# A change to a kernel

A Trainium2 kernel in raw Bass. Each change is traced through the code before it is run; then its result is given, and at the end why.

## The inputs

From the reference program:

~~~python
kernel_name = 'mk_decoder_preln_d1_seqx_r4_5aa9d0'
~~~

The reference program's inputs, by name, type and shape:

~~~text
x: float32 [8, 100, 256]
ctx_1024: float32 [8, 361, 256]
L0_attn_Wq: float32 [256, 256]
L0_attn_bq: float32 [256]
L0_attn_Wk: float32 [256, 256]
L0_attn_bk: float32 [256]
L0_attn_Wv: float32 [256, 256]
L0_attn_bv: float32 [256]
L0_attn_Wo: float32 [256, 256]
L0_attn_bo: float32 [256]
L0_attn_token_positions: int32 [512]
L0_xattn_W: float32 [256, 256]
L0_xattn_b: float32 [256]
L0_ffn_Wg: float32 [256, 8]
L0_ffn_W1: float32 [8, 256, 512]
L0_ffn_W2: float32 [8, 512, 256]
~~~

## The kernel

This version passes the check below. Parts that the changes do not touch are left out, as marked.

~~~python
import concourse.bass as bass
from concourse import mybir
from concourse.alu_op_type import AluOpType as ALU
from contextlib import ExitStack
B, S, D = 8, 100, 256
ROW = D + 2
H, DK = 16, 16
M = 361
E, F = 8, 512
KC = D // 128
FC = F // 128
MC = [128, 128, M - 256]
CAP = B * S // E
EPS = 1e-5
QKW = 2 * D
STACK = 64 + 3 * DK
VW = DK + 1
ROUNDS = (CAP + 7) // 8
SLOT = 128
NT = (B * S + E * (SLOT - 1)) // SLOT
NL = (B * S + SLOT - 1) // SLOT
R16 = 0
RA, RB = 64, 72
RSP = 80
RTOT, RLOW = 144, 208
RCW = 272
def decoder_layer(nc, x, ctx_t, ctx_n, wqkv_t, wo_t, biases, rope, w_x, b_x, wg, w1, w2,
                  ident, causal, router_const, tie_order, before, steps, out):
    fp32, bf16, fp16 = mybir.dt.float32, mybir.dt.bfloat16, mybir.dt.float16
    ACT = mybir.ActivationFunctionType
    AX = mybir.AxisListType
    stack = ExitStack()
    with stack:
        def sb(name, shape, dt=fp32):
            return stack.enter_context(nc.sbuf_tensor(name, shape, dt))
        def pb(name, shape):
            return stack.enter_context(nc.psum_tensor(name, shape, fp32))
        def sem(name):
            return stack.enter_context(nc.semaphore(name))
        xs = sb("xs", [S, B, ROW])
# ... lines 41 to 43 left out
        bias = sb("bias", [S, 4 * D])
# ... lines 45 to 87 left out
        smax = sb("smax", [S, 4, 4])
        big = sb("big", [S, 2 * H * S])
        sm = big[:, 0:H * S].rearrange("p (i h s) -> p i h s", i=4, h=4)
# ... lines 91 to 157 left out
        def pair(width, dt=fp32):
            words = width * (1 if dt is fp32 else 2) // (1 if dt is fp32 else 4)
            tiles = []
            for _ in range(2):
                at = taken[0]
                taken[0] += words
                tiles.append(old_ctx[:, at:at + words] if dt is fp32 else old_ctx[:, at:at + words].bitcast(dt))
            return tiles
# ... lines 166 to 171 left out
        x_sorted = nc.dram_tensor("x_sorted", (NT * SLOT, D), fp32)[:]
        r_sorted = nc.dram_tensor("r_sorted", (NT * SLOT, ROW), fp32)[:]
        out_rows = out.rearrange("b s d -> (b s) d")
        scores = pb("scores", [128, 4, 512])
        bank = [scores[:, i, :] for i in range(4)] + [pb(f"bank{i}", [128, 512])[:] for i in range(4, 8)]
        ld = {n: sem("ld_" + n) for n in
              ("x0", "x", "ident", "wqkv", "rope", "bias", "mask", "wo", "wx", "ctx", "rc")}
# ... lines 179 to 185 left out
        z_ready, zT_made, zT_kept = sem("z_ready"), sem("zT_made"), sem("zT_kept")
        qk_made, v_made, v_kept = sem("qk_made"), sem("v_made"), sem("v_kept")
        rope_step, rope_made, qk_ready = sem("rope_step"), sem("rope_made"), sem("qk_ready")
        xb_ready = sem("xb_ready")
        hi_ready, lo_ready = sem("hi_ready"), sem("lo_ready")
        qkT_made, qkT_kept = sem("qkT_made"), sem("qkT_kept")
        v_step, v_ready = sem("v_step"), sem("v_ready")
        s_made, smax_made, sm_made, p_ready = sem("s_made"), sem("smax_made"), sem("sm_made"), sem("p_ready")
        pT_made, ph_kept, pT_kept, av_made = (sem(n) for n in ("pT_made", "ph_kept", "pT_kept", "av_made"))
        rec_made, o_ready = sem("rec_made"), sem("o_ready")
        oT_made, oT_kept = sem("oT_made"), sem("oT_kept")
        y_made, x1_ready = sem("y_made"), sem("x1_ready")
# ... lines 198 to 220 left out
        def pipeline(eng, last_lag, body):
            def at(i):
                return lambda lag: (i - lag) if 0 <= i - lag < B else None
            for i in range(last_lag + 1):
                body(at(i))
            with eng.Fori(last_lag + 1, B) as i:
                body(lambda lag: i - lag if lag else i)
            for i in range(B, B + last_lag):
                body(at(i))
        def tile_pipeline(eng, step, three_experts=lambda t: [None] * 3):
            def peeled(i, first_tile, e):
                a, b, c = [i - lag if 0 <= i - lag < NT else None for lag in range(3)]
                step(a, b, c, i % 2, [None if t is None else e[t - first_tile] for t in (b, c)])
# ... lines 234 to 243 left out
        def every_second(eng, s, tile, k, past=0):
            n = (16 * (tile // 2 + 1 - past)) if isinstance(tile, int) else (tile - k) * 8 + 16 * (1 - past)
            at_least(eng, s[k], n)
        def at_least(eng, s, value, most=None):
            if isinstance(value, int):
                if most is not None:
                    value = min(value, most)
                if value <= 0:
                    return
            eng.wait_ge(s, value)
        def inverse_deviation(pool, k, b, done):
            pool.wait_ge(mv_made[k], b + 1)
            nc.gpsimd.tensor_add(veps[k][:], mv[k][:, 1:2], eps[:]).then_inc(veps_made[k], 1)
            pool.wait_ge(veps_made[k], b + 1)
            at_least(pool, done, b)
            nc.gpsimd.tensor_tensor(rstd[k][:], veps[k][:], mhalf[:], ALU.pow).then_inc(rstd_made[k], 1)
        def first(b):
            return isinstance(b, int) and b == 0
        def pT_bank(g):
            return bank[5 - g % 2][0:S, 0:4 * S].rearrange("p (h s) -> p h s", h=4)
        def qkT_bank(k):
            return bank[5 - k].bitcast(fp16)[:, 0:H // 2 * S].rearrange("p (j s) -> p j s", j=H // 2)
        def head(n):
            return 2 * (n % (H // 2)) + n // (H // 2)
        block = stack.enter_context(nc.Block())
        @block.sync
        def _(sp):
            sp.dma_start(xs[:, 0, 0:D], x[0]).then_inc(ld["x0"], 16)
            sp.dma_start(idf[:], ident).then_inc(ld["ident"], 16)
            sp.dma_start(wqkv[:], wqkv_t).then_inc(ld["wqkv"], 16)
            sp.dma_start(bias[:], biases.partition_broadcast(S)).then_inc(ld["bias"], 16)
            sp.dma_start(rope_sb[:], rope).then_inc(ld["rope"], 16)
            sp.dma_start(caus, causal).then_inc(ld["mask"], 16)
            sp.dma_start(xs[:, 1:, 0:D], x[1:].rearrange("b s d -> s b d")).then_inc(ld["x"], 16)
            sp.dma_start(wo[:], wo_t).then_inc(ld["wo"], 16)
            sp.dma_start(wx[:], w_x).then_inc(ld["wx"], 16)
# ... lines 280 to 285 left out
            def weights(e):
                at_least(sp, w_low, 2 * e)
                sp.dma_start(w1_in[:], w1[:, bass.ds(e * KC, KC), :]).then_inc(w_in[0], 16)
                sp.dma_start(w2_in[:], w2[:, bass.ds(e * FC, FC), :]).then_inc(w_in[1], 16)
# ... lines 290 to 301 left out
            def load_x(t, k):
                at_least(sp, xT_made, t - 1)
                sp.dma_start(xg[k], x_sorted[bass.ds(t * SLOT, SLOT), :]).then_inc(xg_loaded[k], 16)
            def load_r(t, k):
                at_least(sp, out_ready, t - 1)
                sp.dma_start(rg[k], r_sorted[bass.ds(t * SLOT, SLOT), :]).then_inc(rg_loaded[k], 16)
# ... lines 308 to 319 left out
            load_r(NT - 1, 1)
        def swapped(ap):
            return ap.rearrange("p (n j) -> p n j", j=2)
        @block.gpsimd
        def _(pool):
            nc.gpsimd.memset(eps[:], EPS).then_inc(pool_set, 1)
            nc.gpsimd.memset(mhalf[:], -0.5).then_inc(pool_set, 1)
            pool.wait_ge(pool_set, 2)
            inverse_deviation(pool, 0, 0, z_ready)
            nc.gpsimd.memset(ones[:], 1.0)
            nc.gpsimd.memset(one_row[:], 1.0).then_inc(pool_set, 1)
            nc.gpsimd.memset(blank[:, 0:D + 1], 0.0).then_inc(pool_set, 1)
            nc.gpsimd.memset(blank[:, D + 1:ROW], float(B * S)).then_inc(pool_set, 1)
            pool.wait_ge(ld["bias"], 16)
            pool.wait_ge(ld["rope"], 16)
            nc.gpsimd.tensor_mul(rb[:], bias[:, 0:QKW], rope_sb[:, 0])
            for j in range(2):
                last = nc.gpsimd.tensor_mul(swapped(rb2)[:, :, j], swapped(bias[:, 0:QKW])[:, :, 1 - j],
                                            swapped(rope_sb[:, 1])[:, :, j])
            last.then_inc(rb_step, 1)
            pool.wait_ge(rb_step, 1)
            nc.gpsimd.tensor_add(rb[:], rb[:], rb2).then_inc(rb_step, 1)
            pool.wait_ge(rb_step, 2)
            def body(on):
                b = on(1)
                if b is not None:
                    pool.wait_ge(rope_made, b + 1)
                    at_least(pool, lo_ready, 2 * b)
                    nc.gpsimd.tensor_add(qk[:], t1[:], rb[:]).then_inc(qk_ready, 1)
                b = on(0)
                if b is not None:
                    if not first(b):
                        inverse_deviation(pool, 0, b, z_ready)
                b = on(1)
                if b is not None:
                    for k in range(2):
                        pool.wait_ge(hi_ready, 2 * b + k + 1)
                        nc.gpsimd.tensor_sub(st[:, k, :, 2 - k, :],
                                             qk[:, k * D:(k + 1) * D].rearrange("p (h d) -> p h d", h=H),
                                             st[:, k, :, 0, :]).then_inc(lo_ready, 1)
                    if first(b):
                        pool.wait_ge(ld["wx"], 48)
                        for c in range(KC):
                            nc.gpsimd.tensor_copy(bxw[:, c], bx[:, c:c + 1].to_broadcast([128, S])
                                                  ).then_inc(pool_set, 1)
                    pool.wait_ge(z_ready, b + 1)
                    nc.gpsimd.tensor_add(xs[:, b, 0:D], xs[:, b, 0:D], bias[:, 3 * D:]).then_inc(xb_ready, 1)
                b = on(2)
                if b is not None:
                    vv = v[:].rearrange("p (h d) -> p h d", h=H)
                    pool.wait_ge(v_step, b + 1)
                    nc.gpsimd.tensor_sub(vl[:, :, 0:DK], vv, vh[:, :, 0:DK]).then_inc(v_ready, 1)
                    for k, (src, high, low) in enumerate(((w1_in, w1h, w1l), (w2_in, w2h, w2l))):
                        pool.wait_ge(w_high, 2 * b + k + 1)
                        nc.gpsimd.tensor_sub(low[:, b], src[:], high[:, b]).then_inc(w_low, 1)
            pipeline(pool, 4, body)
            def body(on):
                b = on(0)
                if b is not None:
                    inverse_deviation(pool, 1, b, z2_ready)
                b = on(3)
                if b is not None:
                    inverse_deviation(pool, 2, b, z3_ready)
                    pool.wait_ge(z3_ready, b + 1)
                    nc.gpsimd.tensor_copy(z3a[:, b, :], z3).then_inc(z3_stored, 1)
            pipeline(pool, 4, body)
            pool.wait_ge(z3_stored, B)
            pool.wait_ge(blanked, 32 * NT)
            pool.wait_ge(pos_ready, 1)
            for b in range(B):
                nc.gpsimd.indirect_dma_start(x_sorted, bass.IndirectOffsetOnAxis(pos[:, b:b + 1], 0),
                                             z3a[:, b, :], None).then_inc(scattered, 16)
            pool.wait_ge(r_ready, 1)
            for b in range(B):
                nc.gpsimd.indirect_dma_start(r_sorted, bass.IndirectOffsetOnAxis(pos[:, b:b + 1], 0),
                                             xs[:, b, :], None).then_inc(r_scattered, 16)
            def store(t, k):
                pool.wait_ge(out_ready, t + 1)
                pool.sem_inc(waited_pool, 1)
                nc.gpsimd.indirect_dma_start(out_rows, bass.IndirectOffsetOnAxis(idx[k][:], 0), res[k], None,
                                             bounds_check=B * S - 1, oob_is_err=False).then_inc(out_done[k], 16)
            with pool.Fori(0, NT - 1, 2) as t:
# ... lines 402 to 406 left out
        def _(act):
# ... lines 408 to 412 left out
            def body(on):
                b = on(1)
                if b is not None:
                    act.wait_ge(zT_made, b + 1)
                    at_least(act, v_made, b)
                    nc.scalar.copy(zT[:].rearrange("p c s -> p (c s)"), bank[6][:, 0:KC * S]).then_inc(zT_kept, 1)
                b = on(2)
                if b is not None:
                    act.wait_ge(qkT_made, b + 1)
                    at_least(act, s_made, b)
                    for k, dst in ((0, sTq[:, :, 0:S]), (1, sTk[:])):
                        nc.scalar.copy(dst[0:STACK], qkT_bank(k)[0:STACK]).then_inc(qkT_kept, 1)
                b = on(4)
                if b is not None:
                    act.wait_ge(oT_made, b + 1)
                    at_least(act, y_made, b)
                    nc.scalar.copy(oT[:].rearrange("p c s -> p (c s)"), bank[4][:, 0:KC * S]).then_inc(oT_kept, 1)
                b = on(3)
                def high_parts(*groups):
                    for g in groups:
                        act.wait_ge(pT_made, 4 * b + g + 1)
                        at_least(act, av_made, 4 * b + g - 1)
                        nc.scalar.copy(ph[:, g % 2, :, 0:S], pT_bank(g)).then_inc(ph_kept, 1)
                if b is not None:
                    high_parts(0, 1)
                b = on(1)
                if b is not None:
                    if first(b):
                        act.wait_ge(pads_set, 6)
                    act.wait_ge(qk_ready, b + 1)
                    at_least(act, qkT_made, b)
                    for k in range(2):
                        nc.scalar.copy(st[:, k, :, 0:2 + k:1 + k, :],
                                       qk[:, k * D:(k + 1) * D].rearrange("p (h o d) -> p h o d", h=H, o=1
                                                                          ).to_broadcast([S, H, 2, DK])
                                       ).then_inc(hi_ready, 1)
                b = on(3)
                if b is not None:
                    high_parts(2, 3)
                b = on(2)
                if b is not None:
                    act.wait_ge(sm_made, b + 1)
                    at_least(act, pT_made, 4 * b)
                    nc.scalar.activation(pr.rearrange("p h s -> p (h s)"),
                                         sm.rearrange("p i h s -> p (i h s)"), ACT.Exp).then_inc(p_ready, 1)
                    act.wait_ge(v_kept, b + 1)
                    at_least(act, av_made, 4 * b)
                    nc.scalar.copy(vh[:, :, 0:DK], v[:].rearrange("p (h d) -> p h d", h=H)).then_inc(v_step, 1)
                    for k, (src, high) in enumerate(((w1_in, w1h), (w2_in, w2h))):
                        act.wait_ge(w_in[k], 16 * (b + 1))
                        nc.scalar.copy(high[:, b], src[:]).then_inc(w_high, 1)
            pipeline(act, 4, body)
            act.wait_ge(v_made, B)
            act.wait_ge(m_kept, 1)
            def body(on):
                b = on(3)
                if b is not None:
                    act.wait_ge(p2T_made, b + 1)
                    at_least(act, al_made, b)
                    nc.scalar.copy(p2T[:, 0:2].rearrange("p c s -> p (c s)"), bank[3][:, 0:2 * S]
                                   ).then_inc(p2T_kept, 1)
                    nc.scalar.copy(p2T[0:MC[2], 2], bank[3][0:MC[2], 2 * S:3 * S]).then_inc(p2T_kept, 1)
                b = on(1)
                if b is not None:
                    act.wait_ge(z2T_made, b + 1)
                    at_least(act, g_made, b)
                    nc.scalar.copy(zT[:].rearrange("p c s -> p (c s)"), bank[0][:, 0:KC * S]).then_inc(z2T_kept, 1)
                b = on(4)
                if b is not None:
                    act.wait_ge(z3T_made, b + 1)
                    at_least(act, lg_made, b)
                    nc.scalar.copy(z3c[:].rearrange("p c s -> p (c s)"), bank[5][:, 0:KC * S]).then_inc(z3T_kept, 1)
                b = on(2)
                if b is not None:
                    act.wait_ge(nb_ready, b + 1)
                    at_least(act, p2T_made, b)
                    at_least(act, r2_made, b)
                    nc.scalar.activation(p2, bank[2][0:S, 0:M], ACT.Exp, bias=nb[:],
                                         accum_out=l2[:]).then_inc(p2_ready, 1)
                b = on(1)
                if b is not None:
                    act.wait_ge(g_made, b + 1)
                    at_least(act, a_made, b)
                    for c in range(KC):
                        nc.scalar.activation(gT[:, c], bank[1][:, c * S:(c + 1) * S], ACT.Identity,
                                             bias=wb[:, c:c + 1]).then_inc(g_kept, 1)
            pipeline(act, 4, body)
            act.wait_ge(route_step, 2)
# ... lines 501 to 512 left out
                    at_least(act, f_made, b - 1)
                    nc.scalar.copy(hh[1 - k], hT[1 - k]).then_inc(hh_made, 1)
            tile_pipeline(act, step)
        @block.vector
        def _(dve):
            def statistics(k, b, done):
                if first(b):
                    dve.wait_ge(ld["x0"], 16)
                else:
                    dve.wait_ge(ld["x"], 16)
                dve.sem_inc(waited, 1)
                nc.vector.bn_stats(stats[k][:], xs[:, b, 0:D]).then_inc(stats_made[k], 1)
                dve.wait_ge(stats_made[k], b + 1)
                at_least(dve, done, b)
                dve.sem_inc(waited, 1)
                nc.vector.bn_aggr(mv[k][:], stats[k][:]).then_inc(mv_made[k], 1)
            def normalised(k, b, zb, done, reader):
                dve.wait_ge(rstd_made[k], b + 1)
                at_least(dve, reader, b)
                nc.vector.tensor_scalar(zb, xs[:, b, 0:D], mv[k][:, 0:1], rstd[k][:],
                                        ALU.subtract, ALU.mult).then_inc(done, 1)
            for t, value in ((st, 0.0), (sTq, 0.0), (vh, 1.0), (vl, 0.0), (ph, 0.0), (pl, 0.0)):
                nc.vector.memset(t[:], value).then_inc(pads_set, 1)
            def body(on):
                b = on(1)
                if b is not None:
                    if first(b):
                        dve.wait_ge(ld["rope"], 16)
                    dve.wait_ge(qk_made, b + 1)
                    at_least(dve, qk_ready, b)
                    q = bank[6][0:S, 0:QKW]
                    nc.vector.tensor_tensor(t1[:], q, rope_sb[:, 0], ALU.mult)
                    for j in range(2):
                        last = nc.vector.tensor_tensor(swapped(t2[:])[:, :, j], swapped(q)[:, :, 1 - j],
                                                       swapped(rope_sb[:, 1])[:, :, j], ALU.mult)
                    last.then_inc(rope_step, 1)
                    dve.wait_ge(rope_step, b + 1)
                    nc.vector.tensor_tensor(t1[:], t1[:], t2[:], ALU.add).then_inc(rope_made, 1)
                b = on(2)
                if b is not None:
                    if first(b):
                        dve.wait_ge(ld["bias"], 16)
                    dve.wait_ge(v_made, b + 1)
                    at_least(dve, v_ready, b)
                    nc.vector.tensor_tensor(v[:], bank[7][0:S, 0:D], bias[:, 2 * D:3 * D],
                                            ALU.add).then_inc(v_kept, 1)
                    dve.wait_ge(s_made, b + 1)
                    sv = scores[0:S, :, 0:4 * S].rearrange("p i (h s) -> p i h s", h=4)
                    nc.vector.tensor_reduce(smax[:], sv, AX.X, ALU.max).then_inc(smax_made, 1)
                    dve.wait_ge(smax_made, b + 1)
                    at_least(dve, p_ready, b)
                    nc.vector.tensor_tensor(sm, sv, smax[:].unsqueeze(3).to_broadcast([S, 4, 4, S]),
                                            ALU.subtract).then_inc(sm_made, 1)
                b = on(3)
                def low_parts(*groups):
                    for g in groups:
                        dve.wait_ge(ph_kept, 4 * b + g + 1)
                        nc.vector.tensor_tensor(pl[:, g % 2, :, 0:S], pT_bank(g), ph[:, g % 2, :, 0:S],
                                                ALU.subtract).then_inc(pT_kept, 1)
                if b is not None:
                    low_parts(0, 1)
                b = on(0)
                if b is not None:
                    statistics(0, b, z_ready)
                b = on(3)
                if b is not None:
                    low_parts(2, 3)
                    dve.wait_ge(av_made, 4 * b + 4)
                    ov = scores[0:S, :, 4 * S:4 * (S + VW)].rearrange("p i (n d) -> p i n d", n=4)
                    nc.vector.reciprocal(rec[:], ov[:, :, :, DK]).then_inc(rec_made, 1)
                    dve.wait_ge(rec_made, b + 1)
                    at_least(dve, oT_made, b)
                    nc.vector.tensor_tensor(o[:].rearrange("p (i n d) -> p i n d", i=4, n=4), ov[:, :, :, 0:DK],
                                            rec[:].unsqueeze(3).to_broadcast([S, 4, 4, DK]),
                                            ALU.mult).then_inc(o_ready, 1)
                b = on(0)
                if b is not None:
                    normalised(0, b, z[:], z_ready, zT_made)
                b = on(4)
                if b is not None:
                    dve.wait_ge(y_made, b + 1)
                    dve.wait_ge(xb_ready, b + 1)
                    nc.vector.tensor_tensor(xs[:, b, 0:D], bank[7][0:S, D:2 * D], xs[:, b, 0:D],
                                            ALU.add).then_inc(x1_ready, 1)
            pipeline(dve, 4, body)
            dve.wait_ge(m_made, 1)
            dve.wait_ge(blanked, 32 * NT)
            for c in range(KC):
                nc.vector.tensor_copy(mx[:, c], bank[c][:, 0:D])
                nc.vector.tensor_copy(wb[:, c:c + 1], bank[c][:, D:D + 1])
            nc.vector.tensor_copy(bb[:], bank[0][0:S, D + 1:D + 2]).then_inc(m_kept, 1)
            def body(on):
                b = on(3)
                if b is not None:
                    dve.wait_ge(p2_ready, b + 1)
                    nc.vector.reciprocal(r2[:], l2[:]).then_inc(r2_made, 1)
                b = on(0)
                if b is not None:
                    dve.wait_ge(x1_ready, b + 1)
                    statistics(1, b, z2_ready)
                b = on(2)
                if b is not None:
                    dve.wait_ge(a_made, b + 1)
                    nc.vector.tensor_reduce(mx1[:], bank[2][0:S, 0:M], AX.X, ALU.max).then_inc(mx_step, 1)
                    dve.wait_ge(c_kept, b + 1)
                    dve.wait_ge(mx_step, 2 * b + 1)
                    nc.vector.tensor_tensor(mc[:], mx1[:], cq[:], ALU.add).then_inc(mx_step, 1)
                    dve.wait_ge(mx_step, 2 * b + 2)
                    at_least(dve, p2_ready, b)
                    nc.vector.tensor_tensor(nb[:], cq[:], mc[:], ALU.subtract).then_inc(nb_ready, 1)
                b = on(0)
                if b is not None:
                    if first(b):
                        dve.wait_ge(zT_made, B)
                    normalised(1, b, z[:], z2_ready, z2T_made)
                b = on(3)
                if b is not None:
                    dve.wait_ge(r2_made, b + 1)
                    dve.wait_ge(al_made, b + 1)
                    nc.vector.scalar_tensor_tensor(xs[:, b, 0:D], bank[4][0:S, 0:D], r2[:], xs[:, b, 0:D],
                                                   ALU.mult, ALU.add).then_inc(x2_ready, 1)
                    dve.wait_ge(x2_ready, b + 1)
                    statistics(2, b, z3_ready)
                    normalised(2, b, z3, z3_ready, z3T_made)
                b = on(4)
                if b is not None:
                    dve.wait_ge(lg_made, b + 1)
                    nc.vector.tensor_copy(lg[:, b, :], bank[6][0:S, 0:E]).then_inc(lg_kept, 1)
                b = on(1)
                if b is not None:
                    dve.wait_ge(g_made, b + 1)
                    dve.wait_ge(g_kept, 2 * b + 2)
                    at_least(dve, nb_ready, b)
                    nc.vector.tensor_tensor(cq[:], bank[1][0:S, 2 * S:2 * S + 1], bb[:], ALU.add).then_inc(c_kept, 1)
            pipeline(dve, 4, body)
            steps = [0]
            def link(ins):
                steps[0] += 1
                ins.then_inc(route_step, 1)
                dve.wait_ge(route_step, steps[0])
            def over_e(ap):
                return ap.unsqueeze(1).to_broadcast([S, E, B])
            by_b = lambda t: t[:].rearrange("p e b -> p b e")
            dve.wait_ge(lg_kept, B)
            link(nc.vector.tensor_reduce(lmax[:], lg[:], AX.X, ALU.max))
            link(nc.vector.tensor_tensor(lgm[:], lg[:], lmax[:].unsqueeze(2).to_broadcast([S, B, E]), ALU.subtract))
            dve.wait_ge(lge_ready, 1)
            link(nc.vector.tensor_reduce(lsum[:], lge[:], AX.X, ALU.add))
            link(nc.vector.reciprocal(lrec[:], lsum[:]))
            nc.vector.tensor_tensor(prob[:], lge[:].rearrange("p b e -> p e b"), over_e(lrec[:]),
# ... lines 663 to 678 left out
            link(nc.vector.tensor_scalar(gt[:], pTr[:], thr[:], None, ALU.is_gt))
            link(nc.vector.tensor_reduce(ngt[:], gt[:], AX.X, ALU.add))
            link(nc.vector.tensor_scalar(eq[:], pTr[:], thr[:], None, ALU.is_equal))
            nc.vector.tensor_tensor_scan(cum[:], ones[:], eq[:], 0.0, ALU.mult, ALU.add).then_inc(to_room, 1)
            dve.wait_ge(to_room, 1)
            dve.wait_ge(room_made, 1)
            link(nc.vector.tensor_scalar(room[:], bank[3][0:64, 2:3], float(CAP), None, ALU.add))
            link(nc.vector.scalar_tensor_tensor(tied[:], cum[:], room[:], eq[:], ALU.is_le, ALU.mult))
            nc.vector.tensor_tensor(sel[:], tied[:], gt[:], ALU.max).then_inc(to_sel, 1)
            dve.wait_ge(sel_made, 1)
            selv = bank[4][0:S, 0:64].rearrange("p (e b) -> p e b", e=E)
            link(nc.vector.tensor_reduce(anyone[:], selv.rearrange("p e b -> p b e"), AX.X, ALU.max))
            link(nc.vector.tensor_scalar(free[:], anyone[:], -1.0, 1.0, ALU.mult, ALU.add))
            link(nc.vector.tensor_tensor(selx[:], selv, over_e(free[:]), ALU.max))
            link(nc.vector.tensor_tensor(ps[:], selx[:], prob[:], ALU.mult))
            link(nc.vector.scalar_tensor_tensor(msk[:], selx[:], -1.0, ps[:], ALU.add, ALU.add))
            link(nc.vector.tensor_reduce(best[:], by_b(msk), AX.X, ALU.max))
            link(nc.vector.tensor_tensor(isb[:], msk[:], over_e(best[:]), ALU.is_equal))
            dve.wait_ge(ld["rc"], 64)
            link(nc.vector.tensor_tensor(wt[:], isb[:], tie[:].unsqueeze(2).to_broadcast([S, E, B]), ALU.mult))
            link(nc.vector.tensor_reduce(wmax[:], by_b(wt), AX.X, ALU.max))
            nc.vector.tensor_tensor(hot[:], wt[:], over_e(wmax[:]), ALU.is_equal).then_inc(hot_ready, 1)
            dve.wait_ge(ranks_made, 1)
            link(nc.vector.tensor_copy(count[:].rearrange("p k e b -> p (k e b)"), bank[5][0:S, 0:2 * E * B]))
            tot = count[:, 1]
            link(nc.vector.tensor_reduce(load_e[:], tot, AX.X, ALU.add))
            link(nc.vector.tensor_tensor(fills[:], load_e[:].unsqueeze(2).to_broadcast([S, E, NL]),
                                         stp[:, 0:NL].unsqueeze(1).to_broadcast([S, E, NL]), ALU.is_gt))
            link(nc.vector.tensor_reduce(tiles_e[:], fills[:], AX.X, ALU.add))
            link(nc.vector.tensor_tensor_scan(end_e[:], one_row[:, 0:E],
                                              tiles_e[:], 0.0, ALU.mult, ALU.add))
            link(nc.vector.tensor_tensor_scan(upto[:].rearrange("p e b -> p (e b)"), one_row[:],
                                              tot.rearrange("p e b -> p (e b)"), 0.0, ALU.mult, ALU.add))
            link(nc.vector.tensor_tensor(past[:], end_e[0:1, :].unsqueeze(1).to_broadcast([1, NT, E]),
                                         stp[0:1, NL:NL + NT].unsqueeze(2).to_broadcast([1, NT, E]), ALU.is_le))
            link(nc.vector.tensor_reduce(eidf[:], past[:], AX.X, ALU.add))
            link(nc.vector.tensor_scalar(eidf[:], eidf[:], float(E - 1), None, ALU.min))
            link(nc.vector.tensor_tensor(upto[:], upto[:], tot, ALU.subtract))
            link(nc.vector.tensor_tensor(shift[:], end_e[:], tiles_e[:], ALU.subtract))
            link(nc.vector.scalar_tensor_tensor(shift[:], shift[:], float(SLOT), upto[:, :, 0], ALU.mult, ALU.subtract))
            link(nc.vector.tensor_tensor(place[:], upto[:], count[:, 0], ALU.add))
            link(nc.vector.tensor_tensor(place[:], place[:], shift[:].unsqueeze(2).to_broadcast([S, E, B]), ALU.add))
            link(nc.vector.tensor_tensor(mine[:], place[:], hot[:], ALU.mult))
            link(nc.vector.tensor_reduce(posf[:], by_b(mine), AX.X, ALU.add))
            nc.vector.tensor_copy(pos[:], posf[:]).then_inc(pos_ready, 1)
            nc.vector.tensor_copy(xs[:, :, D], best[:])
            nc.vector.tensor_copy(xs[:, :, D + 1], bef_sb[:, 2 * S:]).then_inc(r_ready, 1)
            link(nc.vector.scalar_tensor_tensor(code[:], eidf[:, 2:], float(E), eidf[:, 1:NT - 1], ALU.mult, ALU.add))
            nc.vector.scalar_tensor_tensor(codes[:], code[:], float(E), eidf[:, 0:NT - 2], ALU.mult, ALU.add
                                           ).then_inc(eid_ready, 1)
            def step(a, b, c, k, e):
                if a is not None:
                    dve.wait_ge(xh_made, a + 1)
                    nc.vector.tensor_tensor(xl[k].rearrange("p c s -> p (c s)"), bank[0][:, 0:KC * SLOT],
                                            xh[k].rearrange("p c s -> p (c s)"), ALU.subtract).then_inc(xl_made, 1)
                if c is not None:
                    every_second(dve, rg_loaded, c, k)
                    every_second(dve, out_done, c, k, 1)
                    nc.vector.tensor_copy(idx[k][:], rg[k][:, D + 1:ROW])
                    dve.wait_ge(f_made, c + 1)
                    nc.vector.scalar_tensor_tensor(res[k], bank[3][:, 0:D], rg[k][:, D:D + 1], rg[k][:, 0:D],
                                                   ALU.mult, ALU.add).then_inc(out_ready, 1)
                if b is not None:
                    dve.wait_ge(hh_made, b + 1)
                    nc.vector.tensor_tensor(hl[1 - k], hT[1 - k], hh[1 - k], ALU.subtract).then_inc(hl_made, 1)
            tile_pipeline(dve, step)
        @block.tensor
        def _(pe):
            mm = nc.tensor.matmul
            pe.wait_ge(ld["ident"], 16)
            pe.wait_ge(masks_cast, 3)
            def body(on):
                b = on(3)
                def probs_transposed(g):
                    if g >= 2:
                        pe.wait_ge(pT_kept, 4 * b + g - 1)
                    for n in range(4):
                        last = nc.tensor.transpose(pT_bank(g)[:, n, :], pr[:, 4 * g + n, :], idf[0:S, 0:S])
                    last.then_inc(pT_made, 1)
                def heads(g):
                    pe.wait_ge(pT_kept, 4 * b + g + 1)
                    if g == 0:
                        pe.wait_ge(v_ready, b + 1)
                        at_least(pe, sm_made, b + 2, B)
                        at_least(pe, o_ready, b)
                    for n in range(4):
                        h = head(4 * g + n)
                        for p, w in ((ph, vh), (ph, vl), (pl, vh)):
                            last = mm(bank[g][:, 4 * S + n * VW:4 * S + (n + 1) * VW], p[:, g % 2, n, :], w[:, h, :],
                                      start=(p is ph and w is vh), stop=(p is pl))
                    last.then_inc(av_made, 1)
                b = on(2)
                if b is not None:
                    at_least(pe, x1_ready, b - 2)
                    at_least(pe, v_kept, b)
                    for c in range(KC):
                        last = mm(bank[7][0:S, 0:D], zT[:, c], wqkv[:, c, QKW:], start=(c == 0), stop=(c == KC - 1))
                    last.then_inc(v_made, 1)
                b = on(1)
                if b is not None:
                    pe.wait_ge(z_ready, b + 1)
                    at_least(pe, rope_made, b)
                    for c in range(KC):
                        last = nc.tensor.transpose(bank[6][:, c * S:(c + 1) * S], z[:, c * 128:(c + 1) * 128],
                                                   idf[0:S, 0:S])
                    last.then_inc(zT_made, 1)
                b = on(2)
                if b is not None:
                    pe.wait_ge(lo_ready, 2 * b + 2)
                    for k in range(2):
                        for j in range(H // 2):
                            last = nc.tensor.transpose(qkT_bank(k)[0:STACK, j, :],
                                                       st[:, k, 2 * j:2 * j + 2].rearrange("p h n d -> p (h n d)")
                                                       [:, 0:STACK], idh[:])
                    last.then_inc(qkT_made, 1)
                b = on(1)
                if b is not None:
                    if first(b):
                        pe.wait_ge(ld["wqkv"], 16)
                    pe.wait_ge(zT_kept, b + 1)
                    for c in range(KC):
                        last = mm(bank[6][0:S, 0:QKW], zT[:, c], wqkv[:, c, 0:QKW], start=(c == 0), stop=(c == KC - 1))
                    last.then_inc(qk_made, 1)
                b = on(2)
                if b is not None:
                    at_least(pe, sm_made, b)
                    at_least(pe, o_ready, b - 1)
                    for i in range(4):
                        mm(bank[i][:, 0:4 * S], idb[:], causb[:], start=True, stop=False)
                    pe.wait_ge(qkT_kept, 2 * b + 2)
                    for n in range(H):
                        r = slice(64 * (n // 8), 64 * (n // 8) + 3 * DK)
                        last = mm(bank[n // 4][:, n % 4 * S:(n % 4 + 1) * S], sTq[r, n % 8, :], sTk[r, n % 8, :],
                                  start=False, stop=(n % 4 == 3))
                    last.then_inc(s_made, 1)
                b = on(4)
                if b is not None:
                    pe.wait_ge(o_ready, b + 1)
                    for c in range(KC):
                        last = nc.tensor.transpose(bank[4][:, c * S:(c + 1) * S], o[:, c * 128:(c + 1) * 128],
                                                   idf[0:S, 0:S])
                    last.then_inc(oT_made, 1)
                b = on(3)
                if b is not None:
                    pe.wait_ge(p_ready, b + 1)
                    probs_transposed(0)
                    if not first(b):
                        pe.wait_ge(oT_kept, b)
                    probs_transposed(1)
                    heads(0)
                    probs_transposed(2)
                    heads(1)
                    probs_transposed(3)
                    heads(2)
                b = on(4)
                if b is not None:
                    if first(b):
                        pe.wait_ge(ld["wo"], 16)
                    pe.wait_ge(oT_kept, b + 1)
                    at_least(pe, v_kept, b + 3, B)
                    at_least(pe, x1_ready, b)
                    for c in range(KC):
                        last = mm(bank[7][0:S, D:2 * D], oT[:, c], wo[:, c], start=(c == 0), stop=(c == KC - 1))
                    last.then_inc(y_made, 1)
                b = on(3)
                if b is not None:
                    heads(3)
            pipeline(pe, 4, body)
            pe.wait_ge(sm_made, B)
            pe.wait_ge(o_ready, B)
            pe.wait_ge(ld["wx"], 48)
            pe.wait_ge(pool_set, 7)
            for c in range(KC):
                i = slice(128 * c, 128 * c + 128)
                for k in range(KC):
                    mm(bank[c][:, 0:D], wx[:, k, i], wx[:, k, :], start=(k == 0), stop=(k == KC - 1))
                for k in range(KC):
                    mm(bank[c][:, D:D + 1], wx[:, k, i], bx[:, k:k + 1], start=(k == 0), stop=(k == KC - 1))
            for k in range(KC):
                last = mm(bank[0][0:S, D + 1:D + 2], bxw[:, k], bx[:, k:k + 1], start=(k == 0), stop=(k == KC - 1))
            last.then_inc(m_made, 1)
            pe.wait_ge(m_kept, 1)
            pe.wait_ge(ld["ctx"], 64)
            def body(on):
                b = on(3)
                if b is not None:
                    pe.wait_ge(p2_ready, b + 1)
                    at_least(pe, p2T_kept, 2 * b)
                    for c in range(3):
                        last = nc.tensor.transpose(bank[3][0:MC[c], c * S:(c + 1) * S],
                                                   p2[:, c * 128:c * 128 + MC[c]], idf[0:S, 0:S])
                    last.then_inc(p2T_made, 1)
                b = on(1)
                if b is not None:
                    pe.wait_ge(z2_ready, b + 1)
                    at_least(pe, z2T_kept, b)
                    for c in range(KC):
                        last = nc.tensor.transpose(bank[0][:, c * S:(c + 1) * S], z[:, c * 128:(c + 1) * 128],
                                                   idf[0:S, 0:S])
                    last.then_inc(z2T_made, 1)
                b = on(2)
                if b is not None:
                    pe.wait_ge(g_kept, 2 * b + 2)
                    at_least(pe, p2_ready, b)
                    for c in range(KC):
                        last = mm(bank[2][0:S, 0:M], gT[:, c], ctxT[:, b, c, :], start=(c == 0), stop=(c == KC - 1))
                    last.then_inc(a_made, 1)
                b = on(4)
                if b is not None:
                    pe.wait_ge(z3_ready, b + 1)
                    at_least(pe, z3T_kept, b)
                    for c in range(KC):
                        last = nc.tensor.transpose(bank[5][:, c * S:(c + 1) * S], z3[:, c * 128:(c + 1) * 128],
                                                   idf[0:S, 0:S])
                    last.then_inc(z3T_made, 1)
                b = on(3)
                if b is not None:
                    pe.wait_ge(p2T_kept, 2 * b + 2)
                    at_least(pe, x2_ready, b)
                    for c in range(3):
                        last = mm(bank[4][0:S, 0:D], p2T[0:MC[c], c], ctxN[0:MC[c], b, c, :],
                                  start=(c == 0), stop=(c == 2))
                    last.then_inc(al_made, 1)
                b = on(1)
                if b is not None:
                    pe.wait_ge(z2T_kept, b + 1)
                    at_least(pe, g_kept, 2 * b)
                    at_least(pe, c_kept, b)
                    for j in range(KC):
                        for c in range(KC):
                            mm(bank[1][:, j * S:(j + 1) * S], mx[:, c, 128 * j:128 * j + 128], zT[:, c],
                               start=(c == 0), stop=(c == KC - 1))
                    for c in range(KC):
                        last = mm(bank[1][0:S, 2 * S:2 * S + 1], zT[:, c], wb[:, c:c + 1],
                                  start=(c == 0), stop=(c == KC - 1))
                    last.then_inc(g_made, 1)
                b = on(4)
                if b is not None:
                    pe.wait_ge(z3T_kept, b + 1)
                    at_least(pe, lg_kept, b)
                    for c in range(KC):
                        last = mm(bank[6][0:S, 0:E], z3c[:, c], wg_sb[:, c], start=(c == 0), stop=(c == KC - 1))
                    last.then_inc(lg_made, 1)
            pipeline(pe, 4, body)
# ... lines 923 to 927 left out
            for i in range(4):
                last = mm(bank[1][0:16, i * S:(i + 1) * S], rc[:, R16 + 16 * i:R16 + 16 * i + 16], pTr[:],
                          start=True, stop=True)
            last.then_inc(half_made, 1)
            pe.wait_ge(to_top, 1)
            mm(bank[2][0:8, 0:CAP], rc[0:16, RA:RA + 8], top[:, 0:CAP], start=True, stop=True)
            mm(bank[2][0:8, CAP:2 * CAP], rc[0:16, RB:RB + 8], top[:, 0:CAP], start=True, stop=True
               ).then_inc(top_made, 1)
            pe.wait_ge(to_thr, 1)
            mm(bank[3][0:64, 0:1], rc[0:8, RSP:RSP + 64], thr8[:], start=True, stop=True).then_inc(thr_made, 1)
            pe.wait_ge(to_room, 1)
            mm(bank[3][0:64, 2:3], rc[:, RTOT:RTOT + 64], ngt[:], start=True, stop=False)
            mm(bank[3][0:64, 2:3], rc[:, RLOW:RLOW + 64], cum[:, S - 1:S], start=False, stop=True
               ).then_inc(room_made, 1)
            pe.wait_ge(to_sel, 1)
# ... lines 943 to 945 left out
            for k in range(2):
                last = mm(bank[5][0:S, k * E * B:(k + 1) * E * B], bef[:, k], hot[:].rearrange("p e b -> p (e b)"),
                          start=True, stop=True)
            last.then_inc(ranks_made, 1)
            pe.wait_ge(w_low, 2 * E)
            pe.wait_ge(eid_ready, 1)
            def three_experts(t):
                code = pe.value_load(codes[0:1, bass.ds(t, 1)], min_val=0, max_val=E ** 3 - 1)
                return [pe.snap((code >> 3 * n) & (E - 1), min_val=0, max_val=E - 1) for n in range(3)]
            def step(a, b, c, k, e):
# ... lines 956 to 962 left out
                if b is not None:
                    pe.wait_ge(xl_made, b + 1)
                    at_least(pe, h_kept, b)
                    for f in range(FC):
                        for n in range(KC):
                            w = slice(f * 128, f * 128 + 128)
                            for wp, xp in ((w1h, xh), (w1h, xl), (w1l, xh)):
                                last = mm(bank[1][:, f * SLOT:(f + 1) * SLOT], wp[:, e[0], n, w], xp[1 - k][:, n],
                                          start=(n == 0 and wp is w1h and xp is xh),
                                          stop=(n == KC - 1 and wp is w1l))
                    last.then_inc(h_made, 1)
                if c is not None:
                    pe.wait_ge(hl_made, c + 1)
                    at_least(pe, out_ready, c)
                    for f in range(FC):
                        for hp, wp in ((hh, w2h), (hh, w2l), (hl, w2h)):
                            last = mm(bank[3][:, 0:D], hp[k][:, f], wp[:, e[1], f, :],
                                      start=(f == 0 and hp is hh and wp is w2h), stop=(f == FC - 1 and hp is hl))
                    last.then_inc(f_made, 1)
            tile_pipeline(pe, step, three_experts)
def shape_constants():
# ... lines 984 to 988 left out
    sin = np.repeat(np.sin(ang), 2, axis=1) * np.tile([-1.0, 1.0], DK // 2)
# ... lines 990 to 1004 left out
    return {"rope": rope.reshape(S, 2, QKW), "ident": np.eye(128, dtype=np.float32),
            "causal": np.tile(causal, (1, 4)), "router_const": rc,
# ... lines 1007 to 1010 left out
def kernel(**inputs):
# ... lines 1012 to 1015 left out
    def chunks(w):
        return w.reshape(-1, 128, w.shape[-1]).transpose(1, 0, 2)
# ... lines 1018 to 1037 left out
    for name, value in data.items():
        arrays[name + "_dram"] = np.ascontiguousarray(value)
        args.append(nc.dram_tensor(name + "_dram", arrays[name + "_dram"].shape, mybir.dt.float32,
                                   kind="ExternalInput").ap())
    out = nc.dram_tensor("out_dram", (B, S, D), mybir.dt.float32, kind="ExternalOutput").ap()
# ... lines 1043 to 1046 left out
~~~

## The check

Each version is built for the chip and then run in the instruction-level simulator with its race detector on. The run must end, and the outputs must be finite and agree with the reference within bounds. A version can fail by a data race, a semaphore race, a deadlock, NaN or inf, wrong values, a read of memory that it has not written, or a refusal by the build. The simulator fills memory that was never written with NaN and refuses most reads of bytes that still belong to an earlier tile.

## Change 1, to the kernel above

~~~diff
--- before.py
+++ after.py
@@ -341,17 +341,15 @@
             nc.gpsimd.tensor_add(rb[:], rb[:], rb2).then_inc(rb_step, 1)
             pool.wait_ge(rb_step, 2)
             def body(on):
+                b = on(0)
+                if b is not None:
+                    if not first(b):
+                        inverse_deviation(pool, 0, b, z_ready)
                 b = on(1)
                 if b is not None:
                     pool.wait_ge(rope_made, b + 1)
                     at_least(pool, lo_ready, 2 * b)
                     nc.gpsimd.tensor_add(qk[:], t1[:], rb[:]).then_inc(qk_ready, 1)
-                b = on(0)
-                if b is not None:
-                    if not first(b):
-                        inverse_deviation(pool, 0, b, z_ready)
-                b = on(1)
-                if b is not None:
                     for k in range(2):
                         pool.wait_ge(hi_ready, 2 * b + k + 1)
                         nc.gpsimd.tensor_sub(st[:, k, :, 2 - k, :],
@@ -534,6 +532,14 @@
             for t, value in ((st, 0.0), (sTq, 0.0), (vh, 1.0), (vl, 0.0), (ph, 0.0), (pl, 0.0)):
                 nc.vector.memset(t[:], value).then_inc(pads_set, 1)
             def body(on):
+                b = on(2)
+                if b is not None:
+                    if first(b):
+                        dve.wait_ge(ld["bias"], 16)
+                    dve.wait_ge(v_made, b + 1)
+                    at_least(dve, v_ready, b)
+                    nc.vector.tensor_tensor(v[:], bank[7][0:S, 0:D], bias[:, 2 * D:3 * D],
+                                            ALU.add).then_inc(v_kept, 1)
                 b = on(1)
                 if b is not None:
                     if first(b):
@@ -550,19 +556,9 @@
                     nc.vector.tensor_tensor(t1[:], t1[:], t2[:], ALU.add).then_inc(rope_made, 1)
                 b = on(2)
                 if b is not None:
-                    if first(b):
-                        dve.wait_ge(ld["bias"], 16)
-                    dve.wait_ge(v_made, b + 1)
-                    at_least(dve, v_ready, b)
-                    nc.vector.tensor_tensor(v[:], bank[7][0:S, 0:D], bias[:, 2 * D:3 * D],
-                                            ALU.add).then_inc(v_kept, 1)
                     dve.wait_ge(s_made, b + 1)
                     sv = scores[0:S, :, 0:4 * S].rearrange("p i (h s) -> p i h s", h=4)
                     nc.vector.tensor_reduce(smax[:], sv, AX.X, ALU.max).then_inc(smax_made, 1)
-                    dve.wait_ge(smax_made, b + 1)
-                    at_least(dve, p_ready, b)
-                    nc.vector.tensor_tensor(sm, sv, smax[:].unsqueeze(3).to_broadcast([S, 4, 4, S]),
-                                            ALU.subtract).then_inc(sm_made, 1)
                 b = on(3)
                 def low_parts(*groups):
                     for g in groups:
@@ -570,15 +566,24 @@
                         nc.vector.tensor_tensor(pl[:, g % 2, :, 0:S], pT_bank(g), ph[:, g % 2, :, 0:S],
                                                 ALU.subtract).then_inc(pT_kept, 1)
                 if b is not None:
-                    low_parts(0, 1)
-                b = on(0)
-                if b is not None:
-                    statistics(0, b, z_ready)
-                b = on(3)
-                if b is not None:
-                    low_parts(2, 3)
+                    low_parts(0, 1, 2, 3)
+                b = on(4)
+                if b is not None:
+                    dve.wait_ge(y_made, b + 1)
+                    dve.wait_ge(xb_ready, b + 1)
+                    nc.vector.tensor_tensor(xs[:, b, 0:D], bank[7][0:S, D:2 * D], xs[:, b, 0:D],
+                                            ALU.add).then_inc(x1_ready, 1)
+                b = on(2)
+                if b is not None:
+                    sv = scores[0:S, :, 0:4 * S].rearrange("p i (h s) -> p i h s", h=4)
+                    dve.wait_ge(smax_made, b + 1)
+                    at_least(dve, p_ready, b)
+                    nc.vector.tensor_tensor(sm, sv, smax[:].unsqueeze(3).to_broadcast([S, 4, 4, S]),
+                                            ALU.subtract).then_inc(sm_made, 1)
+                b = on(3)
+                if b is not None:
                     dve.wait_ge(av_made, 4 * b + 4)
-                    ov = scores[0:S, :, 4 * S:4 * (S + VW)].rearrange("p i (n d) -> p i n d", n=4)
+                    ov = bank[6][0:S, 0:H * VW].rearrange("p (i n d) -> p i n d", i=4, n=4)
                     nc.vector.reciprocal(rec[:], ov[:, :, :, DK]).then_inc(rec_made, 1)
                     dve.wait_ge(rec_made, b + 1)
                     at_least(dve, oT_made, b)
@@ -587,13 +592,8 @@
                                             ALU.mult).then_inc(o_ready, 1)
                 b = on(0)
                 if b is not None:
+                    statistics(0, b, z_ready)
                     normalised(0, b, z[:], z_ready, zT_made)
-                b = on(4)
-                if b is not None:
-                    dve.wait_ge(y_made, b + 1)
-                    dve.wait_ge(xb_ready, b + 1)
-                    nc.vector.tensor_tensor(xs[:, b, 0:D], bank[7][0:S, D:2 * D], xs[:, b, 0:D],
-                                            ALU.add).then_inc(x1_ready, 1)
             pipeline(dve, 4, body)
             dve.wait_ge(m_made, 1)
             dve.wait_ge(blanked, 32 * NT)
@@ -759,12 +759,12 @@
                     pe.wait_ge(pT_kept, 4 * b + g + 1)
                     if g == 0:
                         pe.wait_ge(v_ready, b + 1)
-                        at_least(pe, sm_made, b + 2, B)
+                        at_least(pe, rope_made, b + 3, B)
                         at_least(pe, o_ready, b)
                     for n in range(4):
                         h = head(4 * g + n)
                         for p, w in ((ph, vh), (ph, vl), (pl, vh)):
-                            last = mm(bank[g][:, 4 * S + n * VW:4 * S + (n + 1) * VW], p[:, g % 2, n, :], w[:, h, :],
+                            last = mm(bank[6][:, (4 * g + n) * VW:(4 * g + n + 1) * VW], p[:, g % 2, n, :], w[:, h, :],
                                       start=(p is ph and w is vh), stop=(p is pl))
                     last.then_inc(av_made, 1)
                 b = on(2)
@@ -778,6 +778,7 @@
                 if b is not None:
                     pe.wait_ge(z_ready, b + 1)
                     at_least(pe, rope_made, b)
+                    at_least(pe, o_ready, b - 2)
                     for c in range(KC):
                         last = nc.tensor.transpose(bank[6][:, c * S:(c + 1) * S], z[:, c * 128:(c + 1) * 128],
                                                    idf[0:S, 0:S])
@@ -802,7 +803,6 @@
                 b = on(2)
                 if b is not None:
                     at_least(pe, sm_made, b)
-                    at_least(pe, o_ready, b - 1)
                     for i in range(4):
                         mm(bank[i][:, 0:4 * S], idb[:], causb[:], start=True, stop=False)
                     pe.wait_ge(qkT_kept, 2 * b + 2)
@@ -825,11 +825,6 @@
                     if not first(b):
                         pe.wait_ge(oT_kept, b)
                     probs_transposed(1)
-                    heads(0)
-                    probs_transposed(2)
-                    heads(1)
-                    probs_transposed(3)
-                    heads(2)
                 b = on(4)
                 if b is not None:
                     if first(b):
@@ -842,6 +837,11 @@
                     last.then_inc(y_made, 1)
                 b = on(3)
                 if b is not None:
+                    heads(0)
+                    probs_transposed(2)
+                    heads(1)
+                    probs_transposed(3)
+                    heads(2)
                     heads(3)
             pipeline(pe, 4, body)
             pe.wait_ge(sm_made, B)
~~~

### Trace

1. The hunks, in order.
 - Pool, first hunk: `inverse_deviation(pool, 0, b, z_ready)` for `on(0)` moves ahead of the `on(1)` work. That work (the `qk` add, the `lo_ready` subtractions, `xb_ready`) becomes one block.
 - DVE, start of body: the `v` add (`v_made`, `v_ready`, `v_kept`, bank 7) moves ahead of rope. The reduce into `smax` stays, and the `sm` subtraction moves later.
 - DVE, middle: `low_parts(0, 1, 2, 3)` becomes one run. The `x1_ready` add for `on(4)` comes next, then `sm`, then `rec` and `o`, with `ov` now in bank 6 columns 0 to 271.
 - DVE, end: `statistics(0, ...)` moves from between the two `low_parts` calls to the last block, beside `normalised`.
 - PE, `heads`: the output moves to bank 6, and the wait on `sm_made` b+2 becomes `rope_made` b+3, capped at B.
 - PE, z transpose: it gains `at_least(pe, o_ready, b - 2)`. The scores block loses `o_ready` b-1.
 - PE, end of body: `heads(0)` to `heads(2)` and `probs_transposed(2)`, `(3)` move after the y matmul.
 - The ACT body has no hunk.

2. Bank 6 widths and reuse. The columns are (4g+n)*17, ending at 16*17 = 272, below 512, and `H * VW` = 272 matches. The bank is shared with the z transposes and the qk matmul of `on(1)`. In trip i, `heads(0)` has b = i-3 and waits for `rope_made` >= i, which is rope for batch i-1, so the reads of `q` in bank 6 are complete. The ACT read of the z transposes is complete too, since the qk matmul waited for `zT_kept`. For i = 10 the cap gives 8, the total count. In the other direction, the z transpose of trip i has b = i-1 and waits for `o_ready` >= i-3. Batch i-4, whose heads ran in trip i-1, supplies exactly that count. Both directions of reuse are ordered.

3. Scores banks without `o_ready`. Heads no longer write banks 0 to 3, so only the `smax` and `sm` reads matter. `at_least(pe, sm_made, b)` with b = i-2 needs batch i-3's `sm`, issued in DVE trip i-1. That orders the next causal matmul behind the reads.

4. Bank 7. The V matmul of trip i waits for `x1_ready` >= i-4, which is batch i-5, whose read of columns D to 2D was in DVE trip i-1. The y matmul waits for `v_kept` >= i-1, which is batch i-2, kept in this same trip. The DVE `v` add is first in the body, so it comes before the `x1_ready` add that needs `y_made`. No conflict appears.

5. Can the moved `statistics` and the moved `inverse_deviation` still meet? The queue orders in trip i are:
 - Pool: `inverse_deviation(0, i)` begins with `pool.wait_ge(mv_made[k], b + 1)`, so it waits for `mv_made[0]` >= i+1. After it come `pool.wait_ge(rope_made, b + 1)` and the add that increments `qk_ready`.
 - DVE: v(i-2), rope(i-1), smax(i-2), low_parts(i-3), x1(i-4), sm(i-2), o(i-3), then statistics(i), which is the source of `mv_made[0]` = i+1.
 - ACT: zT(i-1), sTq/sTk(i-2), oT(i-4), `high_parts(0, 1)`(i-3), `act.wait_ge(qk_ready, b + 1)` with the hi copies (i-1), `high_parts(2, 3)`(i-3), exp(i-2).

6. Trip 0: Pool's `inverse_deviation` for batch 0 stands ahead of the loop, and DVE reaches `statistics(0, 0)` with no earlier block active. z_ready becomes 1.

 Trip 1: Pool waits for `mv_made[0]` >= 2. DVE does rope(0), which needs `qk_made` 1; PE supplies it after `zT_kept` 1. DVE then reaches statistics(1), so Pool continues, `qk_ready` becomes 1 and ACT makes the hi copies. This trip completes.

7. Trip 2: Pool waits for `mv_made[0]` >= 3. DVE needs `v_made` 1, `qk_made` 2 and `s_made` 1. PE gives `s_made` after `lo_ready` 2, which Pool made in trip 1, and after `qkT_kept` 2 from ACT, which stands ahead of ACT's `qk_ready` wait. There is no batch for `on(3)`, so DVE passes to sm(0), then statistics(2). Pool resumes and `qk_ready` becomes 2. This trip completes as well.

8. Trip 3 is still in the static prologue (`for i in range(last_lag + 1)`), with b = 3, 2, 1, 0 for lags 0 to 3.
 - DVE reaches `low_parts(0, 1, 2, 3)` with b = 0. For g = 2 it runs `dve.wait_ge(ph_kept, 4 * b + g + 1)`, that is `ph_kept` >= 3.
 - `ph_kept` 1 and 2 come from ACT `high_parts(0, 1)`. Number 3 comes only from `high_parts(2, 3)`, behind `act.wait_ge(qk_ready, b + 1)` with b = 2, that is `qk_ready` >= 3.
 - `qk_ready` 3 comes only from Pool's add for batch 2, now behind `inverse_deviation(pool, 0, 3, z_ready)`, which waits for `mv_made[0]` >= 4.
 - `mv_made[0]` 4 comes only from `bn_aggr` in `statistics(0, 3, ...)`, at the end of DVE's trip 3, behind the wait on `ph_kept` 3.
 The circle is DVE to ACT to Pool to DVE.

9. Is there another source for any link? `statistics(1, ...)` and `statistics(2, ...)` increment `mv_made[1]` and `mv_made[2]`, and lie in the second pipeline. `first(b)` exempts only b = 0 from the Pool wait. In-order queues cannot step past a wait; the Trainium skill's page on the big picture gives each engine its own instruction stream, synchronized only by semaphores. Before the change DVE issued statistics(3) ahead of `low_parts(2, 3)`, and Pool made `qk_ready` ahead of `inverse_deviation`; both escapes are removed. Nothing breaks the circle.

10. Remaining places. The deferred `sm` still reads scores under `smax_made`, and `smax` is not rewritten until the next trip. In trip 3, `heads(0)` needs `rope_made` 3, which DVE gives before `low_parts`, so PE is not the origin of the stall. The left-out lines are not needed for the circle.

11. Weighing. The bank 6 move is ordered both ways, and no race is found in the trips before the stall. The wait circle in trip 3 holds on every schedule, so the forecast is a hang, with DVE on `ph_kept` 3, ACT on `qk_ready` 3 and Pool on `mv_made[0]` 4.

Verdict before the run: it deadlocks (chance of passing: 2 in 100).

### Result

The version deadlocked.

~~~text
DeadlockException: Deadlock detected!
simulate(): machine quiescent with 43 timeline(s) still parked — deadlock:
  core 0 I-1039: parked on SemWait { wait: SyncWait { sync_type: semaphore, id: 154, ant_name: Some("ph_kept"), wait_mode: sem_ge_imm, wait_value: Some(3), wait_reg: None }, receive_overhead_ns: 7 }
  core 0 I-1923: parked on SemWait { wait: SyncWait { sync_type: semaphore, id: 155, ant_name: Some("pT_kept"), wait_mode: sem_ge_imm, wait_value: Some(3), wait_reg: None }, receive_overhead_ns: 29 }
~~~

## Trying a fix

Step 8 found this fault. The message shows `ph_kept` at 3, DVE's wait there, and `pT_kept` at 3, the PE wait behind it. Either Pool's order or DVE's could open the circle; moving `statistics(0, b, z_ready)` ahead of `low_parts` keeps the Pool hunk and the single `low_parts` run.

~~~diff
--- before.py
+++ after.py
@@ -560,4 +560,7 @@
                     sv = scores[0:S, :, 0:4 * S].rearrange("p i (h s) -> p i h s", h=4)
                     nc.vector.tensor_reduce(smax[:], sv, AX.X, ALU.max).then_inc(smax_made, 1)
+                b = on(0)
+                if b is not None:
+                    statistics(0, b, z_ready)
                 b = on(3)
                 def low_parts(*groups):
@@ -593,5 +596,4 @@
                 b = on(0)
                 if b is not None:
-                    statistics(0, b, z_ready)
                     normalised(0, b, z[:], z_ready, zT_made)
             pipeline(dve, 4, body)
~~~

In trip 3 `mv_made[0]` reaches 4 before DVE waits for `ph_kept` 3, so Pool can raise `qk_ready` and ACT can reach `high_parts(2, 3)`. The new place of `statistics` needs only `z_ready` of the previous trip and `s_made`, which depends on earlier Pool work. The counts for banks 6 and 7 hold in later trips. The remaining risk is a race in the bank 6 move that the stall hid, or one in a left-out line. Chance of passing: 88 in 100.

The patched version passed the check.

The pass confirms that earlier `statistics` breaks the circle and that the bank moves hold in the simulator; the patched version was not run on a chip. The patch cures the fault and gives up only the join of `statistics` with `normalised`. The forecast's "needs only" is too narrow: the call also stands behind `dve.wait_ge(qk_made, b + 1)` and the `v_made` wait. No hunk was tested alone.

## Why change 1 failed

A wait holds back everything behind it on its in-order queue, so a circle of such waits cannot end. This comes from the code and from the Trainium skill's big-picture page: each engine runs its own stream, synchronized only through semaphores. Before the change either order, DVE's or Pool's, was enough to keep the circle open. The waits are real instructions, so a chip would hang too (not run).

The trace in hindsight. The forecast of the hang was right, and step 8 decided it. Step 10 rightly clears PE as the origin: `probs_transposed(3)` needs only `pT_kept` 2, and PE first needs 3 in `heads(2)`. The pass of the patched version settles for the simulator that the bank 6 and bank 7 orderings of steps 2 to 4 hold, since it keeps those lines. No deciding step rested on left-out lines.

To carry over. When a change delays a producer on one in-order queue and moves its consumer earlier on another, follow each wait ahead of both through every engine for the first trip in which every lag on that path is active (here trip 3, with lags 0 to 3; lag 4 takes no part), since either move alone may leave an escape that the pair removes.
